# A change to a kernel

A Trainium2 kernel in raw Bass. Each change is traced through the code before it is run; then its result is given, and at the end why.

## The inputs

From the reference program:

~~~python
kernel_name = 'mk_decoder_preln_d1_seqx_r8_bbc4b0'
~~~

The reference program's inputs, by name, type and shape:

~~~text
x: float32 [4, 256, 256]
ctx_2048: float32 [4, 256, 256]
L0_attn_Wq: float32 [256, 2048]
L0_attn_Wk: float32 [256, 2048]
L0_attn_Wv: float32 [256, 2048]
L0_attn_Wo: float32 [2048, 256]
L0_attn_bo: float32 [256]
L0_ffn_gate_weight: float32 [64, 256]
L0_ffn_Wg: float32 [64, 176, 256]
L0_ffn_Wu: float32 [64, 176, 256]
L0_ffn_Wd: float32 [64, 256, 176]
L0_ffn_Sg: float32 [352, 256]
L0_ffn_Su: float32 [352, 256]
L0_ffn_Sd: float32 [256, 352]
~~~

## The kernel

This version passes the check below. Parts that the changes do not touch are left out, as marked.

~~~python
from contextlib import ExitStack
import concourse.bass as bass
from concourse import mybir
ALU = mybir.AluOpType
ACT = mybir.ActivationFunctionType
AX = mybir.AxisListType
F32 = mybir.dt.float32
F32R = mybir.dt.float32r
BF16 = mybir.dt.bfloat16
I32 = mybir.dt.int32
U32 = mybir.dt.uint32
P = 128
QUAD = 32
ALL = slice(None)
BANK = 512
EPS = 1e-5
FLOOR = 1e-6
B, S, D = 4, 256, 256
T = B * S
TILES = T // P
KT = D // P
INNER = 2048
HEAD = 64
GROUP = 512
GROUPS = INNER // GROUP
PAIRS = GROUP // P
TB = S // P
XH = 8
XD = D // XH
XSCALE = 1.0 / float(XD) ** 0.5
E = 64
NG = 8
TOPG = 3
TOPK = 6
CAP = 96
M = 176
MH = M // 2
MHP = 96
MS = 352
MSP = MS // MH
RING = 8
PRING = 4
PAD_E = E + RING
Y_ROWS = T * TOPK
VALS = 6
PAD_V = PAD_E + CAP // VALS
class Chain:
    def __init__(self, eng, sem):
        self.eng, self.sem, self.n, self.off = eng, sem, 0, None
    def link(self, ins):
        ins.then_inc(self.sem, 1)
        self.n += 1
        self.eng.wait_ge(self.sem, self.n if self.off is None else self.off + self.n)
    def enter(self, i, first, per):
        self.off, self.per = (i - first) * per, per
    def leave(self, turns):
        self.off = None
        self.n += (turns - 1) * self.per
def at_least(eng, sem, value):
    if not isinstance(value, int) or value > 0:
        eng.wait_ge(sem, value)
def one(t, i):
    if isinstance(i, int):
        return t[:, i, :]
    return t[:, bass.ds(i, 1), :].rearrange("p a n -> p (a n)")
def col(t, i):
    return t[:, i:i + 1] if isinstance(i, int) else t[:, bass.ds(i, 1)]
def decoder_layer(nc, x_in, ctx_in, wq_in, wk_in, wv_in, wo_in, bo_in, gate_in, wgu_in, wd_in, sgu_in, sd_in, out):
    ctx = ExitStack()
    with ctx:
        def sb(name, shape, dt=F32):
            return ctx.enter_context(nc.sbuf_tensor(name, shape, dt))
        def sem(name):
            return ctx.enter_context(nc.semaphore(name))
        h_rows = nc.dram_tensor("h_rows", (T, D), F32, kind="Internal").ap()
        y_rows = nc.dram_tensor("y_rows", (Y_ROWS + E, D), F32, kind="Internal").ap()
        ps = ctx.enter_context(nc.psum_tensor("ps", [P, 8, BANK], F32))
# ... lines 78 to 82 left out
        iota_c = sb("iota_c", [P, CAP], BF16)
        zeros = sb("zeros", [P, TOPK * D // 2])
        slot_is_own = sb("slot_is_own", [CAP, 1])
        slot_is_last = sb("slot_is_last", [CAP, 1])
        dst_base = sb("dst_base", [CAP, PAD_E])
        eps_t = sb("eps_t", [P, 1])
        bo_row = sb("bo_row", [1, D])
        x_s = sb("x_s", [P, TILES, D])
        xn_s = sb("xn_s", [P, TILES, D])
        stats = sb("stats", [P, TILES, 6])
        mv = sb("mv", [P, TILES, 2])
        std = sb("std", [P, TILES])
        rstd = sb("rstd", [P, TILES])
        ctx_s = sb("ctx_s", [P, B, KT * D])
        gate_s = sb("gate_s", [P, KT, E])
        sgu_s = sb("sgu_s", [P, KT, 2 * MS])
        sd_s = sb("sd_s", [MHP, MSP, D])
        wgu_s = sb("wgu_s", [P, RING, KT * 2 * M])
        wd_s = sb("wd_s", [MHP, RING, 2 * D])
        slot_of = sb("slot_of", [P, TILES, PAD_E])
        vals = sb("vals", [P, TILES, PAD_V, VALS], BF16)
        sh_h = sb("sh_h", [P, 2, MSP, MHP])
        he = sb("he", [CAP, 2, 2, MHP])
        attention_memory = ExitStack()
        ctx.enter_context(attention_memory)
        def sa(name, shape, dt=F32):
            return attention_memory.enter_context(nc.sbuf_tensor(name, shape, dt))
        PART = KT * GROUP
        w_raw = sa("w_raw", [P, 4, PART])
        w_hi = sa("w_hi", [P, 4, PART], F32R)
        w_lo = sa("w_lo", [P, 4, PART], F32R)
        xT_hi = sa("xT_hi", [P, KT, T], F32R)
# ... lines 115 to 141 left out
        g8 = sb("g8", [P, TILES, 8])
        gi8 = sb("gi8", [P, TILES, 8], U32)
        gif = sb("gif", [P, TILES, 8])
        gm = sb("gm", [P, TILES, NG])
        gt = sb("gt", [P, TILES, NG])
        v8 = sb("v8", [P, TILES, 8])
        i8 = sb("i8", [P, TILES, 8], U32)
        i8f = sb("i8f", [P, TILES, 8])
        hT_j = sb("hT_j", [P, 2, KT, P])
        sh_s = sb("sh_s", [P, 2, MS])
        sh_T = sb("sh_T", [MHP, 2, MSP, P])
        ohs = sb("ohs", [P, RING, TILES, CAP], BF16)
        row_of = sb("row_of", [CAP, 1])
        dst_f = sb("dst_f", [CAP, PAD_E])
        src_now = sb("src_now", [CAP, RING], I32)
        dst_now = sb("dst_now", [CAP, RING], I32)
        w_sum = sb("w_sum", [CAP, 1])
        tab = sb("tab", [CAP, VALS])
        w_slot = sb("w_slot", [CAP, PAD_E])
        xe = sb("xe", [CAP, RING, D])
        oe = sb("oe", [CAP, RING, D])
        xeT = sb("xeT", [P, 2, KT, CAP])
        he_a = sb("he_a", [CAP, 2, M])
        heT = sb("heT", [MHP, 2, 2, CAP])
        y_t = [sb(f"y_t{i}", [P, TOPK * D]) for i in range(2)]
        ysum = sb("ysum", [P, 2, D])
        over_s = sb("over_s", [E, D])
        names = """x_loaded bo_loaded ctx_loaded gate_loaded sgu_loaded sd_loaded
            consts zeros_ready y_zeroed dve_step pool_step act_step
            var_ready std_ready xn_ready xT_made xT_moved bo_spread bo_added
# ... lines 172 to 175 left out
            hT_staged sh_gu_made sh_silu sh_mult shT_made shT_moved sh_made sh_added
            vals_ready oh_ready tab_made tab_moved xeT_made xeT_moved gu_made silu_done he_ready heT_made heT_moved
            oe_made oe_moved over_made out_ready out_stored over_loaded""".split()
        s = {n: sem(n) for n in names}
        wgu_loaded = [sem(f"wgu_loaded{i}") for i in range(RING)]
        wd_loaded = [sem(f"wd_loaded{i}") for i in range(RING)]
        gathered = [sem(f"gathered{i}") for i in range(RING)]
        scattered = [sem(f"scattered{i}") for i in range(RING)]
        y_loaded = [sem(f"y_loaded{i}") for i in range(2)]
        w_loaded = [sem(f"w_loaded{n}") for n in "qkvo"]
        block = ctx.enter_context(nc.Block())
        TURNS = E // RING
        PJ = [0, 1]
        KV = 2
        HO = 4
        AT = 6
        AO = 7
        SB = [0, 1, 2, 3]
        TB_ = 4
        AV = [5, 6]
        VT = 7
        PROJ = [("q", h, p) for h in range(2) for p in range(PAIRS)]
        PROJ += [(what, b, t) for b in range(B) for what in "kv" for t in range(TB)]
        NPROJ = len(PROJ)
        NQ = 2 * PAIRS
        WQ, WK, WV, WO = range(4)
        def w_split(g, part):
            return g * 4 + part + 1
        def part_free(eng, g, part):
            if part == WQ:
                at_least(eng, s["projected"], (g - 1) * NPROJ + NQ)
            elif part in (WK, WV):
                at_least(eng, s["projected"], g * NPROJ)
            else:
                at_least(eng, s["attn_made"], g * B * TB)
        @block.sync
        def _(sp):
# ... lines 213 to 215 left out
            def load_group(g):
                cols = slice(g * GROUP, (g + 1) * GROUP) if isinstance(g, int) else bass.ds(g * GROUP, GROUP)
                for part, src in enumerate((wq_in, wk_in, wv_in)):
                    at_least(sp, s["w_lo_ready"], w_split(g - 1, part))
                    sp.dma_start(w_raw[:, part, :].rearrange("p (k n) -> p k n", k=KT),
                                 src[:, cols].rearrange("(k p) n -> p k n", p=P)).then_inc(w_loaded[part], 16)
                at_least(sp, s["w_lo_ready"], w_split(g - 1, WO))
                sp.dma_start(w_raw[:, WO, :].rearrange("p (k n) -> p k n", k=PAIRS),
                             wo_in[cols, :].rearrange("(k p) n -> p k n", p=P)).then_inc(w_loaded[WO], 16)
# ... lines 225 to 232 left out
            for j in range(TILES):
                for i in range(2):
                    rows = P * TOPK // 2
                    sp.dma_start(y_rows[(2 * j + i) * rows:(2 * j + i + 1) * rows, :].rearrange("(p k) n -> p (k n)", p=P),
                                 zeros[:, :]).then_inc(s["y_zeroed"], 16)
            def load_expert(e, turn, i, before):
                if before:
                    sp.wait_ge(s["gu_made"], e - RING + 1)
                sp.dma_start(wgu_s[:, i, :], wgu_in[e] if isinstance(e, int) else
                             wgu_in[bass.ds(e, 1)].rearrange("a p n -> (a p) n")).then_inc(wgu_loaded[i], 16)
                if before:
                    sp.wait_ge(s["oe_made"], e - RING + 1)
                sp.dma_start(wd_s[0:MH, i, :], wd_in[e] if isinstance(e, int) else
                             wd_in[bass.ds(e, 1)].rearrange("a p n -> (a p) n")).then_inc(wd_loaded[i], 16)
            for i in range(RING):
                load_expert(i, 0, i, False)
# ... lines 249 to 259 left out
            for j in range(TILES):
                if j >= 2:
                    sp.wait_ge(s["out_ready"], j - 1)
                sp.dma_start(y_t[j % 2][:, :], y_rows[j * P * TOPK:(j + 1) * P * TOPK, :].rearrange(
                    "(p k) n -> p (k n)", k=TOPK)).then_inc(y_loaded[j % 2], 16)
                if j >= 1:
                    sp.wait_ge(s["out_ready"], j)
# ... lines 267 to 271 left out
        def _(pool):
# ... lines 273 to 281 left out
            def split(g, part):
                pool.wait_ge(s["w_hi_ready"], w_split(g, part))
                pool.tensor_tensor(w_lo[:, part, :], w_raw[:, part, :], w_hi[:, part, :].bitcast(F32),
                                   ALU.subtract).then_inc(s["w_lo_ready"], 1)
# ... lines 286 to 298 left out
            pool.iota(iota_c[:, :], pattern=[[1, CAP]], base=0, channel_multiplier=0,
                      allow_small_or_imprecise_dtypes=True).then_inc(s["consts"], 1)
            link(pool.memset(slot_is_own[:, :], 1.0))
            pool.affine_select(out=slot_is_own[:, :], in_=slot_is_own[:, :], compare_op=ALU.not_equal, fill=0.0,
                               base=-(CAP - 1), pattern=[[0, 1]], channel_multiplier=1).then_inc(s["consts"], 1)
            link(pool.memset(slot_is_last[:, :], 1.0))
            pool.affine_select(out=slot_is_last[:, :], in_=slot_is_last[:, :], compare_op=ALU.is_equal, fill=0.0,
                               base=-(CAP - 1), pattern=[[0, 1]], channel_multiplier=1).then_inc(s["consts"], 1)
            link(pool.iota(dst_base[:, :], pattern=[[1, PAD_E]], base=Y_ROWS, channel_multiplier=0,
                           allow_small_or_imprecise_dtypes=True))
            pool.affine_select(out=dst_base[:, :], in_=dst_base[:, :], compare_op=ALU.is_equal, fill=-1.0,
                               base=-(CAP - 1), pattern=[[0, PAD_E]], channel_multiplier=1).then_inc(s["consts"], 1)
            link(pool.memset(vals[:, :, :, :], 0.0))
            pool.iota(vals[:, :, 0:E, 0], pattern=[[0, TILES], [0, E]], base=0, channel_multiplier=1,
                      allow_small_or_imprecise_dtypes=True).then_inc(s["consts"], 1)
            pool.iota(vals[:, :, 0:E, 1], pattern=[[P, TILES], [0, E]], base=0, channel_multiplier=0,
                      allow_small_or_imprecise_dtypes=True).then_inc(s["consts"], 1)
            pool.memset(slot_of[:, :, :], -1.0).then_inc(s["consts"], 1)
            with pool.Fori(1, GROUPS) as g:
                for part in range(4):
                    split(g, part)
            def cross(b):
                at_least(pool, s["s_made"], b * XH)
                at_least(pool, s["vT_made"], b)
                pool.wait_ge(s["ctx_loaded"], 16)
                pool.wait_ge(s["attn_added"], GROUPS * B)
                pool.tensor_copy(ctx_b[:, :, :].rearrange("p k n -> p (k n)"), one(ctx_s, b)).then_inc(s["ctx_staged"], 1)
                for h in range(XH):
                    pool.wait_ge(s["rcp_done"], b * XH + h + 1)
                    i = h % PRING
                    inverse = prs[:, i, :].rearrange("p (m a) -> p m a", a=1).broadcast_to([P, 2, D])
                    pool.tensor_tensor(p_s[:, i, :, :], p_s[:, i, :, :], inverse, ALU.mult).then_inc(s["p_normed"], 1)
            cross(0)
            with pool.Fori(1, B) as b:
                cross(b)
            def stage_tokens(j0):
                for i in range(2):
                    at_least(pool, s["sh_gu_made"], j0 + i - 1)
                    pool.wait_ge(s["xT_moved"], TILES)
                    src = (xnT[:, :, (j0 + i) * P:(j0 + i + 1) * P] if isinstance(j0, int)
                           else xnT[:, :, bass.ds((j0 + i) * P, P)])
                    pool.tensor_copy(hT_j[:, i, :, :], src).then_inc(s["hT_staged"], 1)
            stage_tokens(0)
            with pool.Fori(1, TILES // 2) as half:
                stage_tokens(half * 2)
            bound = pool.alloc_register()
            def gather(e, turn, i):
                pool.wait_ge(s["tab_moved"], e + 1)
                at_least(pool, s["xeT_made"], e - RING + 1)
                pool.wait_ge(s["h_stored"], 16 * TILES)
                pool.reg_add(bound, pool.zero_reg, T - 1)
                pool.indirect_dma_start(xe[:, i, :], None, h_rows, bass.IndirectOffsetOnAxis(ap=src_now[:, i:i + 1], axis=0),
                                        bounds_check=bound, oob_is_err=False).then_inc(gathered[i], 16)
            def scatter(e, i):
                pool.wait_ge(s["oe_moved"], e + 1)
                pool.wait_ge(s["y_zeroed"], 32 * TILES)
                pool.reg_add(bound, pool.zero_reg, Y_ROWS + E - 1)
                pool.indirect_dma_start(y_rows, bass.IndirectOffsetOnAxis(ap=dst_now[:, i:i + 1], axis=0), oe[:, i, :], None,
                                        bounds_check=bound, oob_is_err=False).then_inc(scattered[i], 16)
            for e in range(RING):
                gather(e, 0, e)
            def turn(r, last=False):
                for i in range(RING):
                    scatter(r * RING + i, i)
                    if not last:
                        gather(r * RING + i + RING, r + 1, i)
            turn(0)
            with pool.Fori(1, TURNS - 1) as r:
                turn(r)
            turn(TURNS - 1, True)
        @block.scalar
        def _(act):
            def root(n):
                act.wait_ge(s["var_ready"], n)
                nc.scalar.activation(std[:, :], mv[:, :, 1], ACT.Sqrt, bias=eps_t[:, 0:1]).then_inc(s["std_ready"], 1)
            def move_transposed(first, to):
                for c in range(TILES // 2):
                    act.wait_ge(s["xT_made"], first + c + 1)
                    nc.scalar.copy(to[:, :, 2 * c * P:(2 * c + 2) * P].rearrange("p k (i n) -> p k i n", i=2),
                                   ps[:, c, :].rearrange("p (i k n) -> p k i n", i=2, k=KT)).then_inc(s["xT_moved"], 1)
            def split(g, part):
                act.wait_ge(w_loaded[part], g * 16 + 16)
                part_free(act, g, part)
                nc.scalar.copy(w_hi[:, part, :], w_raw[:, part, :]).then_inc(s["w_hi_ready"], 1)
# ... lines 383 to 386 left out
            def high_heads(N, t):
                act.wait_ge(s["aT_made"], N * TB + t + 1)
                at_least(act, s["attn_made"], (N - 1) * TB + t + 1)
                nc.scalar.copy(aT_hi[:, :, t * P:(t + 1) * P],
                               ps[:, AT, :].rearrange("p (a n) -> p a n", a=PAIRS)).then_inc(s["aT_hi_ready"], 1)
            def move_projection(g, n):
# ... lines 393 to 405 left out
                ins.then_inc(s["proj_moved"], 1)
            def attend(g, first=False, last=False):
                for n in range(NPROJ):
                    move_projection(g, n)
                    if n in (2, 3) and not first:
                        high_heads(g * B - 1, n - 2)
                    if n == NQ - 1:
                        for part in (WK, WV, WO):
                            split(g, part)
                    if n >= NQ + 2 * TB and (n - NQ) % (2 * TB) >= TB:
                        high_heads(g * B + (n - NQ) // (2 * TB) - 1, (n - NQ) % TB)
                    if n == NQ + 4 * TB - 1 and not last:
                        split(g + 1, WQ)
# ... lines 419 to 425 left out
            def cross(b):
                act.wait_ge(s["vT_made"], b + 1)
                at_least(act, s["av_made"], b * XH)
                nc.scalar.copy(vT_s[:, :, :], ps[:, VT, :].rearrange("p (k n) -> p k n", k=KT)).then_inc(s["vT_moved"], 1)
                for h in range(XH):
                    act.wait_ge(s["max_ready"], b * XH + h + 1)
                    at_least(act, s["t_made"], b * XH + h - PRING + 1)
                    for m in range(2):
                        ins = nc.scalar.activation(p_s[:, h % PRING, m, :], ps[:, SB[h % 4], m * D:(m + 1) * D], ACT.Exp,
                                                   bias=nmx[:, h % PRING, m:m + 1], scale=XSCALE,
                                                   accum_out=psm[:, h % PRING, m:m + 1])
                    ins.then_inc(s["exp_done"], 1)
# ... lines 438 to 444 left out
            def shared(j0):
                for i in range(2):
                    act.wait_ge(s["sh_gu_made"], j0 + i + 1)
                    at_least(act, s["sh_mult"], j0 + i - 1)
                    nc.scalar.activation(sh_s[:, i, :], ps[:, 0, 0:MS], ACT.Silu).then_inc(s["sh_silu"], 1)
                    act.wait_ge(s["shT_made"], j0 + i + 1)
                    at_least(act, s["sh_made"], j0 + i - 1)
                    nc.scalar.copy(sh_T[:, i, :, :], ps[0:MHP, 2, :].rearrange("p (k n) -> p k n", k=MSP)).then_inc(s["shT_moved"], 1)
# ... lines 453 to 457 left out
            def silu(e, i):
                act.wait_ge(s["gu_made"], e + 1)
                at_least(act, s["he_ready"], e - 1)
                nc.scalar.activation(he_a[:, i % 2, :], ps[0:CAP, i % 2, 0:M], ACT.Silu).then_inc(s["silu_done"], 1)
            def move_heT(e, i):
                act.wait_ge(s["heT_made"], e + 1)
                at_least(act, s["oe_made"], e - 1)
                nc.scalar.copy(heT[:, i % 2, :, :], ps[0:MHP, 3, 0:2 * CAP].rearrange("p (k n) -> p k n", k=2)).then_inc(s["heT_moved"], 1)
            def move_oe(e, turn, i):
                act.wait_ge(s["oe_made"], e + 1)
                if not isinstance(turn, int) or turn > 0:
                    act.wait_ge(scattered[i], turn * 16)
                nc.scalar.copy(dst_now[:, i:i + 1], col(dst_f, e))
                nc.scalar.mul(oe[:, i, :], ps[0:CAP, 4 + i % 2, 0:D], col(w_slot, e)).then_inc(s["oe_moved"], 1)
            silu(0, 0)
            silu(1, 1)
            move_heT(0, 0)
            def turn(r, last=False):
                for i in range(RING):
                    e = r * RING + i
                    if not last or i < RING - 2:
                        silu(e + 2, i)
                    if not last or i < RING - 1:
                        move_heT(e + 1, i + 1)
                    move_oe(e, r, i)
# ... lines 483 to 487 left out
        def _(dve):
            chain = Chain(dve, s["dve_step"])
            link = chain.link
            def flat(t):
                return t[:, :, :].rearrange("p a n -> p (a n)")
# ... lines 493 to 518 left out
            nc.vector.tensor_tensor(x_s[:, :, :], x_s[:, :, :],
                                    ps[:, 7, 0:D].rearrange("p (a n) -> p a n", a=1).broadcast_to([P, TILES, D]),
                                    ALU.add).then_inc(s["bo_added"], 1)
            dve.wait_ge(s["bo_added"], 1)
            def lay_kv(N):
                dve.wait_ge(s["kv_made"], N + 1)
                at_least(dve, s["heads_made"], N * TB)
                kv = ps[:, KV:KV + 2, :].rearrange("p a (c n) -> p (a c) n", c=2)
                for h in range(2):
                    r = slice(h * HEAD, (h + 1) * HEAD)
                    ins = nc.vector.tensor_copy(kv_s[r, :, h, :], kv[r, :, h * (HEAD + 1):(h + 1) * (HEAD + 1)])
                ins.then_inc(s["kv_laid"], 1)
# ... lines 531 to 544 left out
            def low_heads(N, t):
                dve.wait_ge(s["aT_hi_ready"], N * TB + t + 1)
                cols = slice(t * P, (t + 1) * P)
                nc.vector.tensor_tensor(aT_lo[:, :, cols], ps[:, AT, :].rearrange("p (a n) -> p a n", a=PAIRS),
                                        aT_hi[:, :, cols].bitcast(F32), ALU.subtract).then_inc(s["aT_lo_ready"], 1)
            def add_attention(N, b):
                dve.wait_ge(s["attn_made"], (N + 1) * TB)
                xs = x_s[:, 2 * b:2 * b + 2, :].rearrange("p a n -> p (a n)")
                at_least(dve, s["attn_added"], N)
                nc.vector.tensor_tensor(xs, xs, ps[:, AO, :], ALU.add).then_inc(s["attn_added"], 1)
            def finish(N, b, lay_next):
                for t in range(TB):
                    norm_heads(N, t)
                for t in range(TB):
                    low_heads(N, t)
                if lay_next:
                    lay_kv(N + 1)
                add_attention(N, b)
            def attend(g, first=False):
                if not first:
                    finish(g * B - 1, B - 1, False)
                lay_kv(g * B)
                for b in range(B - 1):
                    finish(g * B + b, b, True)
# ... lines 569 to 574 left out
            def add_cross(b, half):
                dve.wait_ge(s["av_made"], b * XH + 4 * half + 4)
                dve.wait_ge(s["q_ready"], b + 1)
                xs = one(x_s, b * 2 + half)
                nc.vector.tensor_tensor(xs, xs, ps[:, AV[half], 0:D], ALU.add).then_inc(s["av_added"], 1)
            def cross(b):
                at_least(dve, s["s_made"], b * XH)
# ... lines 582 to 586 left out
                for h in range(XH + 3):
                    if h < XH:
# ... lines 589 to 593 left out
                        nc.vector.tensor_scalar(nmx[:, h % PRING, :], mx[:, h % PRING, :], -XSCALE, None,
                                                ALU.mult).then_inc(s["max_ready"], 1)
                    if 1 <= h <= XH:
                        i = (h - 1) % PRING
# ... lines 598 to 619 left out
            def spread(t):
                return t.rearrange("p (j a) -> p j a", a=1).broadcast_to(wide)
# ... lines 622 to 637 left out
            for n in range(TOPG):
                chosen = gif[:, :, n:n + 1].broadcast_to([P, TILES, NG])
                link(nc.vector.tensor_tensor((gt if n else gm)[:, :, :], groups, chosen, ALU.is_equal))
                if n:
                    link(nc.vector.tensor_tensor(gm[:, :, :], gm[:, :, :], gt[:, :, :], ALU.add))
            link(nc.vector.tensor_tensor(flat(tmp).rearrange("p (c n) -> p c n", n=E // NG),
                                         flat(sc).rearrange("p (c n) -> p c n", n=E // NG),
                                         flat(gm).rearrange("p (c a) -> p c a", a=1).broadcast_to([P, TILES * NG, E // NG]),
                                         ALU.mult))
            for j in range(TILES):
                ins = nc.vector.max(v8[:, j, :], tmp[:, j, :])
# ... lines 649 to 653 left out
            experts = iota_e[:, :].rearrange("p (a n) -> p a n", a=1).broadcast_to(wide)
            for n in range(TOPK):
                chosen = i8f[:, :, n:n + 1].broadcast_to(wide)
                if n == 0:
                    link(nc.vector.tensor_tensor(rank1[:, :, :], experts, chosen, ALU.is_equal))
                    continue
                link(nc.vector.tensor_tensor(oh[:, :, :], experts, chosen, ALU.is_equal))
                link(nc.vector.scalar_tensor_tensor(out=rank1[:, :, :], in0=oh[:, :, :], scalar=float(n + 1),
                                                    in1=rank1[:, :, :], op0=ALU.mult, op1=ALU.add))
            nc.vector.tensor_scalar(mask_b[:, :, :], rank1[:, :, :], 0.0, None, ALU.is_gt).then_inc(s["mask_ready"], 1)
            link(nc.vector.tensor_scalar(mask[:, :, :], rank1[:, :, :], 0.0, None, ALU.is_gt))
            link(nc.vector.tensor_tensor(w_te[:, :, :], tmp[:, :, :], mask[:, :, :], ALU.mult))
            nc.vector.tensor_copy(vals[:, :, 0:E, 2], rank1[:, :, :])
            link(nc.vector.tensor_copy(vals[:, :, 0:E, 3], w_te[:, :, :]))
# ... lines 668 to 671 left out
            dve.wait_ge(s["pos_made"], 1)
            link(nc.vector.tensor_scalar(cnt1[:, :], ps[:, 6, 0:E], -1.0, None, ALU.add))
            link(nc.vector.tensor_copy(flat(pos), ps[:, 5, :]))
            last_one = cnt1[:, :].rearrange("p (a n) -> p a n", a=1).broadcast_to(wide)
            link(nc.vector.tensor_tensor(ra[:, :, :], pos[:, :, :], last_one, ALU.is_equal))
            link(nc.vector.scalar_tensor_tensor(out=rb[:, :, :], in0=pos[:, :, :], scalar=float(CAP - 1), in1=ra[:, :, :],
                                                op0=ALU.is_lt, op1=ALU.max))
            link(nc.vector.tensor_tensor(rb[:, :, :], rb[:, :, :], mask[:, :, :], ALU.mult))
            link(nc.vector.tensor_scalar(ra[:, :, :], pos[:, :, :], float(CAP - 1), 1.0, ALU.min, ALU.add))
            link(nc.vector.tensor_tensor(ra[:, :, :], ra[:, :, :], rb[:, :, :], ALU.mult))
            link(nc.vector.tensor_scalar(slot_of[:, :, 0:E], ra[:, :, :], -1.0, None, ALU.add))
            nc.vector.scalar_tensor_tensor(out=w_over[:, :, :], in0=pos[:, :, :], scalar=float(CAP - 1),
                                           in1=w_te[:, :, :], op0=ALU.is_ge, op1=ALU.mult).then_inc(s["over_ready"], 1)
            def one_hot(e, i):
                at_least(dve, s["tab_made"], e - RING + 1)
                slots = (slot_of[:, :, e:e + 1] if isinstance(e, int) else slot_of[:, :, bass.ds(e, 1)])
                nc.vector.tensor_tensor(ohs[:, i % RING, :, :], slots.broadcast_to([P, TILES, CAP]),
                                        iota_c[:, :].rearrange("p (a n) -> p a n", a=1).broadcast_to([P, TILES, CAP]),
                                        ALU.is_equal).then_inc(s["oh_ready"], 1)
            def tables(e, i):
                dve.wait_ge(s["tab_made"], e + 1)
                at_least(dve, s["xeT_made"], e - RING + 1)
                link(nc.vector.tensor_copy(tab[:, :], ps[0:CAP, 6, 0:VALS]))
                link(nc.vector.tensor_tensor(src_now[:, i:i + 1], tab[:, 0:1], tab[:, 1:2], ALU.add))
                link(nc.vector.tensor_reduce(w_sum[:, :], tab[:, 3:6], AX.X, ALU.add))
                nc.vector.tensor_scalar(col(w_slot, e), w_sum[:, :], slot_is_own[:, 0:1], slot_is_last[:, 0:1],
                                        ALU.mult, ALU.add)
                link(nc.vector.scalar_tensor_tensor(out=row_of[:, :], in0=src_now[:, i:i + 1], scalar=float(TOPK),
                                                    in1=tab[:, 2:3], op0=ALU.mult, op1=ALU.add))
                nc.vector.tensor_scalar(col(dst_f, e), row_of[:, :], slot_is_own[:, 0:1], col(dst_base, e),
                                        ALU.mult, ALU.add).then_inc(s["tab_moved"], 1)
            def move_xeT(e, i):
                dve.wait_ge(s["xeT_made"], e + 1)
                at_least(dve, s["gu_made"], e - 1)
                nc.vector.tensor_copy(xeT[:, i % 2, :, :].rearrange("p k n -> p (k n)"),
                                      ps[:, 2, 0:KT * CAP]).then_inc(s["xeT_moved"], 1)
            def mult(e, i):
                dve.wait_ge(s["silu_done"], e + 1)
                at_least(dve, s["heT_made"], e - 1)
                nc.vector.tensor_tensor(he[:, i % 2, :, 0:MH], he_a[:, i % 2, :].rearrange("p (k n) -> p k n", k=2),
                                        ps[0:CAP, i % 2, M:2 * M].rearrange("p (k n) -> p k n", k=2),
                                        ALU.mult).then_inc(s["he_ready"], 1)
            def shared(j0):
                for i in range(2):
                    dve.wait_ge(s["sh_silu"], j0 + i + 1)
                    at_least(dve, s["shT_made"], j0 + i - 1)
                    nc.vector.tensor_tensor(sh_h[:, i, :, 0:MH], sh_s[:, i, :].rearrange("p (k n) -> p k n", k=MSP),
                                            ps[:, 1, 0:MS].rearrange("p (k n) -> p k n", k=MSP), ALU.mult).then_inc(s["sh_mult"], 1)
                    dve.wait_ge(s["sh_made"], j0 + i + 1)
                    xs = one(x_s, j0 + i)
                    nc.vector.tensor_tensor(xs, xs, ps[:, 3, 0:D], ALU.add).then_inc(s["sh_added"], 1)
            shared(0)
            with dve.Fori(1, TILES // 2) as half:
                shared(half * 2)
            dve.wait_ge(s["dve_step"], chain.n)
            def next_tables(first, end):
                for e in range(first, end):
                    one_hot(e + 1, e + 1)
                    tables(e, e)
            one_hot(0, 0)
            next_tables(0, RING // 2)
            move_xeT(0, 0)
            move_xeT(1, 1)
            mult(0, 0)
            next_tables(RING // 2, RING // 2 + 2)
            move_xeT(2, 0)
            mult(1, 1)
            next_tables(RING // 2 + 2, RING)
            def turn(r, last=False):
                for i in range(RING):
                    e = r * RING + i
                    if not last or i < RING - 2:
                        mult(e + 2, i)
                    if not last or i < RING - 3:
                        move_xeT(e + 3, i + 3)
                    if not last:
                        tables(e + RING, i)
                        one_hot(e + RING + 1, i + 1)
            before = chain.n
            turn(0)
            with dve.Fori(1, TURNS - 1) as r:
                chain.enter(r, 1, chain.n - before)
                turn(r)
            chain.leave(TURNS - 2)
            turn(TURNS - 1, True)
            dve.wait_ge(s["sh_added"], TILES)
            for j in range(TILES):
                dve.wait_ge(y_loaded[j % 2], 16 * (j // 2 + 1))
                link(nc.vector.tensor_reduce(ysum[:, j % 2, :], y_t[j % 2][:, :].rearrange("p (k n) -> p n k", k=TOPK), AX.X, ALU.add))
                link(nc.vector.tensor_tensor(x_s[:, j, :], x_s[:, j, :], ysum[:, j % 2, :], ALU.add))
                dve.wait_ge(s["over_made"], j + 1)
                nc.vector.tensor_tensor(x_s[:, j, :], x_s[:, j, :], ps[:, j % 4, 0:D], ALU.add).then_inc(s["out_ready"], 1)
        @block.tensor
        def _(pe):
            def transpose_all(first, ready):
                pe.wait_ge(s["xn_ready"], ready)
                for c in range(TILES // 2):
                    for i in range(2):
                        for k in range(KT):
                            q = i * KT + k
                            ins = pe.transpose(ps[:, c, q * P:(q + 1) * P], xn_s[:, 2 * c + i, k * P:(k + 1) * P], ident[:, :])
                    ins.then_inc(s["xT_made"], 1)
# ... lines 774 to 779 left out
            def exact(bank, pairs):
                n = 0
                for (l_hi, l_lo), (r_hi, r_lo) in pairs:
                    for lhsT, rhs in ((l_hi, r_hi), (l_hi, r_lo), (l_lo, r_hi)):
                        ins = pe.matmul(bank, lhsT, rhs, start=(n == 0), stop=(n == 3 * len(pairs) - 1))
                        n += 1
                return ins
            def parts(hi, lo, *at):
                return hi[at], lo[at]
            def project(g, n):
                what, b, t = PROJ[n]
# ... lines 791 to 796 left out
                for k in range(KT):
                    if what == "q":
                        lhsT = parts(w_hi, w_lo, ALL, WQ, slice(k * GROUP + t * P, k * GROUP + (t + 1) * P))
                        rhs = parts(xT_hi, xT_lo, ALL, k, slice(b * GROUP, (b + 1) * GROUP))
                    else:
                        lhsT = parts(xT_hi, xT_lo, ALL, k, slice((TB * b + t) * P, (TB * b + t + 1) * P))
                        rhs = parts(w_hi, w_lo, ALL, WK if what == "k" else WV, slice(k * GROUP, (k + 1) * GROUP))
                    pairs.append((lhsT, rhs))
                exact(ps[:, PJ[n % 2], :], pairs).then_inc(s["projected"], 1)
            def keys_values(g, b):
                pe.wait_ge(s["proj_moved"], g * NPROJ + NQ + (b + 1) * 2 * TB)
                at_least(pe, s["kv_laid"], g * B + b)
                for p in range(PAIRS):
                    for t in range(TB):
                        ins = pe.matmul(ps[:, KV + p // 2, (p % 2) * D:(p % 2) * D + 2 * (HEAD + 1)],
                                        k_s[:, t, p * P:(p + 1) * P], v_s[:, t, 2 * p:2 * p + 2, :].rearrange("p a n -> p (a n)"),
                                        start=(t == 0), stop=(t == TB - 1))
                ins.then_inc(s["kv_made"], 1)
            def heads(N, b, t):
                if t == 0:
                    pe.wait_ge(s["kv_laid"], N + 1)
                at_least(pe, s["heads_normed"], N * TB + t)
                for p in range(PAIRS):
                    w = 2 * (HEAD + 1)
                    ins = pe.matmul(ps[:, HO + p // 2, (p % 2) * w:(p % 2 + 1) * w], qT[:, p, (b * TB + t) * P:(b * TB + t + 1) * P],
                                    kv_s[:, p, :, :].rearrange("p a n -> p (a n)"), start=True, stop=True)
                ins.then_inc(s["heads_made"], 1)
            def transpose_heads(N, t):
                pe.wait_ge(s["heads_normed"], N * TB + t + 1)
                at_least(pe, s["aT_lo_ready"], N * TB + t)
                for p in range(PAIRS):
                    ins = pe.transpose(ps[:, AT, p * P:(p + 1) * P], a_s[:, t, 2 * p:2 * p + 2, :].rearrange("p a n -> p (a n)"),
                                       ident[:, :])
                ins.then_inc(s["aT_made"], 1)
            def attention_out(g, N, b, t):
                pe.wait_ge(s["aT_lo_ready"], N * TB + t + 1)
                if t == 0:
                    at_least(pe, s["attn_added"], N)
                    if b == 0:
                        pe.wait_ge(s["w_lo_ready"], w_split(g, WO))
                exact(ps[:, AO, t * D:(t + 1) * D],
                      [(parts(aT_hi, aT_lo, ALL, p, slice(t * P, (t + 1) * P)),
                        parts(w_hi, w_lo, ALL, WO, slice(p * D, (p + 1) * D))) for p in range(PAIRS)]).then_inc(s["attn_made"], 1)
            def attend(g, first=False):
                N, b = g * B - 1, B - 1
# ... lines 842 to 853 left out
                for b in range(B - 1):
                    N = g * B + b
# ... lines 856 to 928 left out
            for j in range(TILES):
                for i in range(j + 1):
                    pe.matmul(ps[:, 5, j * E:(j + 1) * E], (before_b if i == j else ones_b)[:, :], mask_b[:, i, :],
                              start=(i == 0), stop=(i == j))
            for i in range(TILES):
# ... lines 934 to 941 left out
            def shared(j0):
                for i in range(2):
                    pe.wait_ge(s["hT_staged"], j0 + i + 1)
                    at_least(pe, s["sh_mult"], j0 + i)
                    for half in range(2):
                        for k in range(KT):
                            ins = pe.matmul(ps[:, half, 0:MS], hT_j[:, i, k, :], sgu_s[:, k, half * MS:(half + 1) * MS],
                                            start=(k == 0), stop=(k == KT - 1))
                    ins.then_inc(s["sh_gu_made"], 1)
                    pe.wait_ge(s["sh_mult"], j0 + i + 1)
                    at_least(pe, s["shT_moved"], j0 + i)
                    for k in range(MSP):
                        ins = pe.transpose(ps[0:MHP, 2, k * P:(k + 1) * P], sh_h[:, i, k, :], ident[:, :])
                    ins.then_inc(s["shT_made"], 1)
                    pe.wait_ge(s["shT_moved"], j0 + i + 1)
                    at_least(pe, s["sh_added"], j0 + i)
                    for k in range(MSP):
                        ins = pe.matmul(ps[:, 3, 0:D], sh_T[:, i, k, :], sd_s[:, k, :], start=(k == 0), stop=(k == MSP - 1))
                    ins.then_inc(s["sh_made"], 1)
            shared(0)
            with pe.Fori(1, TILES // 2) as half:
                shared(half * 2)
            pe.wait_ge(s["sh_added"], TILES)
            pe.wait_ge(s["overT_moved"], 1)
            pe.wait_ge(s["vals_ready"], 1)
            WIDE = CAP // VALS
            def table(e, i):
                pe.wait_ge(s["oh_ready"], e + 1)
                at_least(pe, s["tab_moved"], e)
                for j in range(TILES):
                    v = vals[:, j, e:e + WIDE, :] if isinstance(e, int) else vals[:, j, bass.ds(e, WIDE), :]
                    ins = pe.matmul(ps[0:CAP, 6, 0:WIDE * VALS], ohs[:, i % RING, j, :], v.rearrange("p a n -> p (a n)"), start=(j == 0), stop=(j == TILES - 1))
                ins.then_inc(s["tab_made"], 1)
            def transpose_tokens(e, turn, i):
                pe.wait_ge(gathered[i % RING], turn * 16 + 16)
                at_least(pe, s["xeT_moved"], e)
                for k in range(KT):
                    ins = pe.transpose(ps[:, 2, k * CAP:(k + 1) * CAP], xe[:, i % RING, k * P:(k + 1) * P], ident[0:CAP, 0:CAP])
                ins.then_inc(s["xeT_made"], 1)
            def gate_up(e, turn, i):
                pe.wait_ge(wgu_loaded[i % RING], turn * 16 + 16)
                pe.wait_ge(s["xeT_moved"], e + 1)
                at_least(pe, s["he_ready"], e - 1)
                for k in range(KT):
                    ins = pe.matmul(ps[0:CAP, i % 2, 0:2 * M], xeT[:, i % 2, k, :], wgu_s[:, i % RING, k * 2 * M:(k + 1) * 2 * M],
                                    start=(k == 0), stop=(k == KT - 1))
                ins.then_inc(s["gu_made"], 1)
            def transpose_hidden(e, i):
                pe.wait_ge(s["he_ready"], e + 1)
                at_least(pe, s["heT_moved"], e)
                for k in range(2):
                    ins = pe.transpose(ps[0:MHP, 3, k * CAP:(k + 1) * CAP], he[:, i % 2, k, :], ident[0:CAP, 0:CAP])
                ins.then_inc(s["heT_made"], 1)
            def down(e, turn, i):
                pe.wait_ge(wd_loaded[i % RING], turn * 16 + 16)
                pe.wait_ge(s["heT_moved"], e + 1)
                at_least(pe, s["oe_moved"], e - 1)
                for k in range(2):
                    ins = pe.matmul(ps[0:CAP, 4 + i % 2, 0:D], heT[:, i % 2, k, :], wd_s[:, i % RING, k * D:(k + 1) * D],
                                    start=(k == 0), stop=(k == 1))
                ins.then_inc(s["oe_made"], 1)
            for e in range(RING // 2):
                table(e, e)
            transpose_tokens(0, 0, 0)
            transpose_tokens(1, 0, 1)
            gate_up(0, 0, 0)
            for e in range(RING // 2, RING // 2 + 2):
                table(e, e)
            transpose_tokens(2, 0, 2)
            gate_up(1, 0, 1)
            transpose_hidden(0, 0)
            for e in range(RING // 2 + 2, RING):
                table(e, e)
            def turn(r, last=False):
                for i in range(RING):
                    e = r * RING + i
                    if not last or i < RING - 2:
                        gate_up(e + 2, r + (i + 2) // RING, i + 2)
                    if not last or i < RING - 1:
                        transpose_hidden(e + 1, i + 1)
                    down(e, r, i)
                    if not last or i < RING - 3:
                        transpose_tokens(e + 3, r + (i + 3) // RING, i + 3)
                    if not last:
                        table(e + RING, i)
            turn(0)
            with pe.Fori(1, TURNS - 1) as r:
                turn(r)
            turn(TURNS - 1, True)
            pe.wait_ge(s["over_loaded"], 16)
            pe.wait_ge(s["oe_moved"], E)
            for j in range(TILES):
                at_least(pe, s["out_ready"], j - 3)
                pe.matmul(ps[:, j % 4, 0:D], w_overT[:, j * P:(j + 1) * P], over_s[:, :], start=True, stop=True).then_inc(s["over_made"], 1)
def kernel(x, ctx_2048, L0_attn_Wq, L0_attn_Wk, L0_attn_Wv, L0_attn_Wo, L0_attn_bo, L0_ffn_gate_weight,
           L0_ffn_Wg, L0_ffn_Wu, L0_ffn_Wd, L0_ffn_Sg, L0_ffn_Su, L0_ffn_Sd):
    import numpy as np
    import concourse.bacc as bacc
    from concourse.bass_utils import run_bass_kernel_spmd
    def by_rows(w):
        return np.ascontiguousarray(np.asarray(w).T.reshape(KT, P, -1).transpose(1, 0, 2))
    gu = np.concatenate([np.asarray(L0_ffn_Wg), np.asarray(L0_ffn_Wu)], axis=1)
    arrays = {
# ... lines 1045 to 1059 left out
    args = [nc.dram_tensor(k, v.shape, mybir.dt.from_np(v.dtype), kind="ExternalInput").ap() for k, v in arrays.items()]
    args.append(nc.dram_tensor("out", (T, D), F32, kind="ExternalOutput").ap())
    decoder_layer(nc, *args)
    r = run_bass_kernel_spmd(nc, [arrays], core_ids=[0])
    return r.results[0]["out"].reshape(B, S, D)
~~~

## The check

Each version is built for the chip and then run in the instruction-level simulator with its race detector on. The run must end, and the outputs must be finite and agree with the reference within bounds. A version can fail by a data race, a semaphore race, a deadlock, NaN or inf, wrong values, a read of memory that it has not written, or a refusal by the build. The simulator fills memory that was never written with NaN and refuses most reads of bytes that still belong to an earlier tile.

## Change 1, to the kernel above

~~~diff
--- before.py
+++ after.py
@@ -99,7 +99,7 @@
         sd_s = sb("sd_s", [MHP, MSP, D])
         wgu_s = sb("wgu_s", [P, RING, KT * 2 * M])
         wd_s = sb("wd_s", [MHP, RING, 2 * D])
-        slot_of = sb("slot_of", [P, TILES, PAD_E])
+        slot_of = sb("slot_of", [P, TILES, PAD_E], BF16)
         vals = sb("vals", [P, TILES, PAD_V, VALS], BF16)
         sh_h = sb("sh_h", [P, 2, MSP, MHP])
         he = sb("he", [CAP, 2, 2, MHP])
@@ -151,12 +151,12 @@
         sh_s = sb("sh_s", [P, 2, MS])
         sh_T = sb("sh_T", [MHP, 2, MSP, P])
         ohs = sb("ohs", [P, RING, TILES, CAP], BF16)
-        row_of = sb("row_of", [CAP, 1])
+        row_of = sb("row_of", [CAP, 2])
         dst_f = sb("dst_f", [CAP, PAD_E])
         src_now = sb("src_now", [CAP, RING], I32)
         dst_now = sb("dst_now", [CAP, RING], I32)
-        w_sum = sb("w_sum", [CAP, 1])
-        tab = sb("tab", [CAP, VALS])
+        w_sum = sb("w_sum", [CAP, 2])
+        tab = sb("tab", [CAP, 2, VALS])
         w_slot = sb("w_slot", [CAP, PAD_E])
         xe = sb("xe", [CAP, RING, D])
         oe = sb("oe", [CAP, RING, D])
@@ -185,6 +185,7 @@
         w_loaded = [sem(f"w_loaded{n}") for n in "qkvo"]
         block = ctx.enter_context(nc.Block())
         TURNS = E // RING
+        WIDE = CAP // VALS
         PJ = [0, 1]
         KV = 2
         HO = 4
@@ -194,6 +195,7 @@
         TB_ = 4
         AV = [5, 6]
         VT = 7
+        TAB = [6, 7]
         PROJ = [("q", h, p) for h in range(2) for p in range(PAIRS)]
         PROJ += [(what, b, t) for b in range(B) for what in "kv" for t in range(TB)]
         NPROJ = len(PROJ)
@@ -343,7 +345,7 @@
                 stage_tokens(half * 2)
             bound = pool.alloc_register()
             def gather(e, turn, i):
-                pool.wait_ge(s["tab_moved"], e + 1)
+                pool.wait_ge(s["tab_moved"], turn * (RING // 2) + i // 2 + 1)
                 at_least(pool, s["xeT_made"], e - RING + 1)
                 pool.wait_ge(s["h_stored"], 16 * TILES)
                 pool.reg_add(bound, pool.zero_reg, T - 1)
@@ -689,17 +691,19 @@
                                         iota_c[:, :].rearrange("p (a n) -> p a n", a=1).broadcast_to([P, TILES, CAP]),
                                         ALU.is_equal).then_inc(s["oh_ready"], 1)
             def tables(e, i):
-                dve.wait_ge(s["tab_made"], e + 1)
-                at_least(dve, s["xeT_made"], e - RING + 1)
-                link(nc.vector.tensor_copy(tab[:, :], ps[0:CAP, 6, 0:VALS]))
-                link(nc.vector.tensor_tensor(src_now[:, i:i + 1], tab[:, 0:1], tab[:, 1:2], ALU.add))
-                link(nc.vector.tensor_reduce(w_sum[:, :], tab[:, 3:6], AX.X, ALU.add))
-                nc.vector.tensor_scalar(col(w_slot, e), w_sum[:, :], slot_is_own[:, 0:1], slot_is_last[:, 0:1],
+                dve.wait_ge(s["tab_made"], e + 2)
+                at_least(dve, s["xeT_made"], e - RING + 2)
+                two = slice(e, e + 2) if isinstance(e, int) else bass.ds(e, 2)
+                link(nc.vector.tensor_copy(tab[:, :, :], ps[0:CAP, TAB[i // 2 % 2], 0:2 * WIDE * VALS].rearrange(
+                    "p (a n) -> p a n", a=2)[:, :, 0:VALS]))
+                link(nc.vector.tensor_tensor(src_now[:, i:i + 2], tab[:, :, 0], tab[:, :, 1], ALU.add))
+                link(nc.vector.tensor_reduce(w_sum[:, :], tab[:, :, 3:6], AX.X, ALU.add))
+                nc.vector.tensor_scalar(w_slot[:, two], w_sum[:, :], slot_is_own[:, 0:1], slot_is_last[:, 0:1],
                                         ALU.mult, ALU.add)
-                link(nc.vector.scalar_tensor_tensor(out=row_of[:, :], in0=src_now[:, i:i + 1], scalar=float(TOPK),
-                                                    in1=tab[:, 2:3], op0=ALU.mult, op1=ALU.add))
-                nc.vector.tensor_scalar(col(dst_f, e), row_of[:, :], slot_is_own[:, 0:1], col(dst_base, e),
-                                        ALU.mult, ALU.add).then_inc(s["tab_moved"], 1)
+                link(nc.vector.scalar_tensor_tensor(out=row_of[:, :], in0=src_now[:, i:i + 2], scalar=float(TOPK),
+                                                    in1=tab[:, :, 2], op0=ALU.mult, op1=ALU.add))
+                nc.vector.scalar_tensor_tensor(out=dst_f[:, two], in0=row_of[:, :], scalar=slot_is_own[:, 0:1],
+                                               in1=dst_base[:, two], op0=ALU.mult, op1=ALU.add).then_inc(s["tab_moved"], 1)
             def move_xeT(e, i):
                 dve.wait_ge(s["xeT_made"], e + 1)
                 at_least(dve, s["gu_made"], e - 1)
@@ -725,8 +729,9 @@
                 shared(half * 2)
             dve.wait_ge(s["dve_step"], chain.n)
             def next_tables(first, end):
-                for e in range(first, end):
+                for e in range(first, end, 2):
                     one_hot(e + 1, e + 1)
+                    one_hot(e + 2, e + 2)
                     tables(e, e)
             one_hot(0, 0)
             next_tables(0, RING // 2)
@@ -745,7 +750,8 @@
                     if not last or i < RING - 3:
                         move_xeT(e + 3, i + 3)
                     if not last:
-                        tables(e + RING, i)
+                        if i % 2 == 1:
+                            tables(e + RING - 1, i - 1)
                         one_hot(e + RING + 1, i + 1)
             before = chain.n
             turn(0)
@@ -964,66 +970,82 @@
             pe.wait_ge(s["sh_added"], TILES)
             pe.wait_ge(s["overT_moved"], 1)
             pe.wait_ge(s["vals_ready"], 1)
-            WIDE = CAP // VALS
-            def table(e, i):
-                pe.wait_ge(s["oh_ready"], e + 1)
-                at_least(pe, s["tab_moved"], e)
-                for j in range(TILES):
+            def table(e, i, turn, parts=range(TILES)):
+                for j in parts:
+                    if j == 0:
+                        pe.wait_ge(s["oh_ready"], e + 1)
+                        at_least(pe, s["tab_moved"], turn * (RING // 2) + i // 2 - 1)
                     v = vals[:, j, e:e + WIDE, :] if isinstance(e, int) else vals[:, j, bass.ds(e, WIDE), :]
-                    ins = pe.matmul(ps[0:CAP, 6, 0:WIDE * VALS], ohs[:, i % RING, j, :], v.rearrange("p a n -> p (a n)"), start=(j == 0), stop=(j == TILES - 1))
-                ins.then_inc(s["tab_made"], 1)
-            def transpose_tokens(e, turn, i):
+                    q = i % 2 * WIDE * VALS
+                    ins = pe.matmul(ps[0:CAP, TAB[i // 2 % 2], q:q + WIDE * VALS], ohs[:, i % RING, j, :], v.rearrange("p a n -> p (a n)"),
+                                    start=(j == 0), stop=(j == TILES - 1))
+                    if j == TILES - 1:
+                        ins.then_inc(s["tab_made"], 1)
+            def no_table(k):
+                pass
+            def transpose_tokens(e, turn, i, beside=no_table):
                 pe.wait_ge(gathered[i % RING], turn * 16 + 16)
                 at_least(pe, s["xeT_moved"], e)
                 for k in range(KT):
                     ins = pe.transpose(ps[:, 2, k * CAP:(k + 1) * CAP], xe[:, i % RING, k * P:(k + 1) * P], ident[0:CAP, 0:CAP])
-                ins.then_inc(s["xeT_made"], 1)
-            def gate_up(e, turn, i):
+                    if k == KT - 1:
+                        ins.then_inc(s["xeT_made"], 1)
+                    beside(k)
+            def gate_up(e, turn, i, beside=no_table):
                 pe.wait_ge(wgu_loaded[i % RING], turn * 16 + 16)
                 pe.wait_ge(s["xeT_moved"], e + 1)
                 at_least(pe, s["he_ready"], e - 1)
                 for k in range(KT):
                     ins = pe.matmul(ps[0:CAP, i % 2, 0:2 * M], xeT[:, i % 2, k, :], wgu_s[:, i % RING, k * 2 * M:(k + 1) * 2 * M],
                                     start=(k == 0), stop=(k == KT - 1))
-                ins.then_inc(s["gu_made"], 1)
-            def transpose_hidden(e, i):
+                    if k == KT - 1:
+                        ins.then_inc(s["gu_made"], 1)
+                    beside(k)
+            def transpose_hidden(e, i, beside=no_table):
                 pe.wait_ge(s["he_ready"], e + 1)
                 at_least(pe, s["heT_moved"], e)
                 for k in range(2):
                     ins = pe.transpose(ps[0:MHP, 3, k * CAP:(k + 1) * CAP], he[:, i % 2, k, :], ident[0:CAP, 0:CAP])
-                ins.then_inc(s["heT_made"], 1)
-            def down(e, turn, i):
+                    if k == 1:
+                        ins.then_inc(s["heT_made"], 1)
+                    beside(k)
+            def down(e, turn, i, beside=no_table):
                 pe.wait_ge(wd_loaded[i % RING], turn * 16 + 16)
                 pe.wait_ge(s["heT_moved"], e + 1)
                 at_least(pe, s["oe_moved"], e - 1)
                 for k in range(2):
                     ins = pe.matmul(ps[0:CAP, 4 + i % 2, 0:D], heT[:, i % 2, k, :], wd_s[:, i % RING, k * D:(k + 1) * D],
                                     start=(k == 0), stop=(k == 1))
-                ins.then_inc(s["oe_made"], 1)
+                    if k == 1:
+                        ins.then_inc(s["oe_made"], 1)
+                    beside(k)
             for e in range(RING // 2):
-                table(e, e)
+                table(e, e, 0)
             transpose_tokens(0, 0, 0)
             transpose_tokens(1, 0, 1)
             gate_up(0, 0, 0)
             for e in range(RING // 2, RING // 2 + 2):
-                table(e, e)
+                table(e, e, 0)
             transpose_tokens(2, 0, 2)
             gate_up(1, 0, 1)
             transpose_hidden(0, 0)
             for e in range(RING // 2 + 2, RING):
-                table(e, e)
+                table(e, e, 0)
+            TABLE_PARTS = [[(0, 1), (2, 3)], [(4, 5), (6, 7)]]
+            def beside(step, r, i, last):
+                if last:
+                    return no_table
+                return lambda k: table((r + 1) * RING + i, i, r + 1, TABLE_PARTS[step][k])
             def turn(r, last=False):
                 for i in range(RING):
                     e = r * RING + i
                     if not last or i < RING - 2:
-                        gate_up(e + 2, r + (i + 2) // RING, i + 2)
+                        gate_up(e + 2, r + (i + 2) // RING, i + 2, beside(0, r, i, last))
                     if not last or i < RING - 1:
                         transpose_hidden(e + 1, i + 1)
-                    down(e, r, i)
+                    down(e, r, i, beside(1, r, i, last))
                     if not last or i < RING - 3:
                         transpose_tokens(e + 3, r + (i + 3) // RING, i + 3)
-                    if not last:
-                        table(e + RING, i)
             turn(0)
             with pe.Fori(1, TURNS - 1) as r:
                 turn(r)
~~~

### Trace

1. The hunks in order.
- `slot_of` becomes BF16.
- `row_of` and `w_sum` become [96, 2]; `tab` becomes [96, 2, 6].
- `WIDE = 16` moves up; `TAB = [6, 7]` is new.
- Pool `gather` waits `tab_moved >= turn*4 + i//2 + 1`.
- DVE `tables` handles experts e and e+1 from bank `TAB[i//2%2]`, with one `tab_moved` increment per pair.
- `next_tables` steps by 2 with two `one_hot` calls; the DVE `turn` calls `tables(e+7, i-1)` at odd i only.
- PE `table` writes columns `q:q+96` of bank 6 or 7, waits `tab_moved >= turn*4 + i//2 - 1`, and is cut into parts placed inside `gate_up` (j 0..3) and `down` (j 4..7).

2. Does BF16 hold `slot_of`? Its values are -1..95, exact in bf16. The writers are `pool.memset(..., -1.0)` and the DVE `tensor_scalar`, both into SBUF. Columns 64..71 keep -1, and `one_hot(64)` at the end of turn 6 reads column 64.

3. Counts. Pair m is experts 2m, 2m+1; `tab_moved` reaches m+1 after it. `gather(e)` has e = 8*turn + i, so it waits e//2 + 1: gather(0) 1, gather(7) 4, gather(8) 5, gather(63) 32. The DVE issues 4 pairs in the prologue and 4 per turn for turns 0..6, 32 in all. PE `table(e)` waits m-1, meaning pair m-2, the previous reader of the same bank, is done: table(4) waits 1, table(8) waits 3, table(63) waits 30. `tables` waits `tab_made >= e+2`, both groups finished. The chain has four links per call, 16 per turn, equal in turn 0 and the loop, so `chain.n - before` is the right period.

4. Bank collision or lost written-bits? While the DVE reads pair m's bank, the PE can write only pair m+1, in the other bank; pair m+2 is held by `tab_moved >= m+1`. Within a bank, group e ends at j=7 in `down` of step i, and group e+1 starts in `gate_up` of step i+1. Its `start=True` clears bits after group e has closed. The Trainium skill, PSUM — Partial Sum Buffer, states that this clears bits, not data, over one bank only, and that matmuls complete in program order. The interleaved groups use banks 0/1, 4/5 and 3, never 6 or 7. The read view is columns 0:192 split in two, taking 0:6 and 96:102, both written.

5. Bank 7 is new here. The printed earlier users are `bo_added`, AO and VT; their DVE readers precede `sh_added`, and the ACT reader precedes ACT's `shared`, which `sh_added >= TILES` follows. Lines 934 to 941 and 453 to 457 are left out; the PE waits `overT_moved` and `vals_ready` before any table.

6. Prologue deadlock? DVE: one_hot(0,1,2), tables(0) needs `tab_made` 2; PE table 0 and 1 need `oh_ready` 1 and 2. Then one_hot(3,4), tables(2) needs 4, met by PE tables 2 and 3. PE tables 4, 5 need one_hot(5), issued after `mult(0)`, which needs gate_up(0), issued earlier on PE. Tables 6, 7 need one_hot(7), after `mult(1)`, likewise met. one_hot(8) waits `tab_made >= 1`, so slot 0 is free. `oh_ready` is 9 at the end.

7. Steady deadlock? PE step e: gate_up(e+2) with table(e+8) j0..3, heT(e+1), down(e) with j4..7, xT(e+3). Table j0 needs one_hot(e+8), issued at the end of DVE step e-1, behind move_xeT(e+2) (PE step e-1) and, for odd e-1, tables(e+6) needing `tab_made >= e+8`, set in PE step e-1. heT(e+1) needs mult(e+1) from DVE step e-1. xT(e+3) needs gather(e+3), needing its pair, made in DVE step e-5 or e-4, and issued on Pool after scatter(e-5). Every wait points backward; table(63) completes in step 55 and turn 7 has `no_table`.

8. `ohs` reuse: one_hot(e) waits `tab_made >= e-7`, so group e-8 has finished with slot e%8. Closed.

9. `src_now` overwritten under a gather? tables(e) writes columns i and i+1, last read by gather(e-8) and gather(e-7). It waits `xeT_made >= e-6`, so transpose(e-7) is done, and each transpose waited on its `gathered` semaphore. For tables(8): `xeT_made >= 2` covers gathers 0 and 1. The gather's read follows `tab_moved`, incremented after the linked write.

10. `w_slot` and `dst_f` read by ACT `move_oe(e)`: it waits `oe_made >= e+1`, which descends from gather(e), which waited `tab_moved` for the pair. The register-indexed reads `col(w_slot, e)` go against DVE writes of columns e+7, e+8, disjoint bytes.

11. Same-engine hazards on the DVE. The `w_slot` instruction reads `w_sum` after its link and carries no increment; the linked `row_of` instruction follows it, and the wait on that link precedes all later work. The last instruction reads `row_of` after its link and increments `tab_moved`, which the DVE does not wait on directly. The next `row_of` write comes in the next `tables`, behind three links of later DVE instructions; ScalarE, VectorE and GpSimdE queues are strict FIFO by the same PSUM page. The next `tab` write follows the link on the last `tab` reader. In the prologue one_hot(1) and one_hot(2) write different slots.

12. Operands. The copy takes one PSUM input, fp32 to fp32 SBUF. `tab[:, :, 0]` is [96, 2] with step 6, `src_now[:, i:i+2]` is [96, 2]; the reduce of [96, 2, 3] over X gives [96, 2]. The final `scalar_tensor_tensor` has two SBUF tensors and a pointer scalar, all starting at partition 0, and computes `row_of*own + dst_base`, as before. `in1=dst_base[:, two]` and `out=dst_f[:, two]` use a register offset inside `Fori`; the highest is 62:64 of 72 columns. On PE, `(r+1)*RING+i` feeds `bass.ds(e, WIDE)`, highest 63+16 = 79 of 88. Waits are positive in every loop trip: r=0 gives 3 at i=0. How many registers the eight separate dynamic slices per table need is not stated; the Trainium skill does not say, and the count of such matmuls per turn is unchanged at 64.

13. After the loop the overflow matmuls use banks 0..3, untouched by the change. `oe_made` and `gu_made` stay on the last matmul of their groups.

14. No count disagrees and no wait cycle was found. The riskiest new access is the PE writing bank 6 or 7 while the DVE copies from the other, closed by `at_least(pe, s["tab_moved"], turn * (RING // 2) + i // 2 - 1)` and `dve.wait_ge(s["tab_made"], e + 2)`. The remaining risk lies in a builder refusal or an unprinted user of bank 7. The version should pass.

Verdict before the run: it passes the check (chance of passing: 80 in 100).

### Result

The version passed the check.

## Why change 1 passed

A near version failed with a data race:

~~~text
PsumBankConflict: PSUM bank conflict (core 0): PE WRITE(ps) and the earlier DVE READ(ps) both use PSUM bank 6, partitions 0-31, and nothing orders them: the earlier instruction is DVE instruction #487 and engine PE is only synchronized with DVE instructions through #486.
Prior Instruction I-2392 : DVE TensorCopy wait:S[tab_made]>=2 out=[dt.float32@tab_set:[[12, 96], [1, 12]]] in=[dt.float32@ps_set+3072:[[4096, 96], [96, 2], [1, 6]]]  update:S[dve_step]++1
[cut]
~~~

From that version to this one:

~~~diff
--- before.py
+++ after.py
@@ -187,5 +187,4 @@
         TURNS = E // RING
         WIDE = CAP // VALS
-        TAB = 4
         PJ = [0, 1]
         KV = 2
@@ -197,4 +196,5 @@
         AV = [5, 6]
         VT = 7
+        TAB = [6, 7]
         PROJ = [("q", h, p) for h in range(2) for p in range(PAIRS)]
         PROJ += [(what, b, t) for b in range(B) for what in "kv" for t in range(TB)]
@@ -695,6 +695,5 @@
                 at_least(dve, s["xeT_made"], e - RING + 2)
                 two = slice(e, e + 2) if isinstance(e, int) else bass.ds(e, 2)
-                q = i % TAB * WIDE * VALS
-                link(nc.vector.tensor_copy(tab[:, :, :], ps[0:CAP, 6, q:q + 2 * WIDE * VALS].rearrange(
+                link(nc.vector.tensor_copy(tab[:, :, :], ps[0:CAP, TAB[i // 2 % 2], 0:2 * WIDE * VALS].rearrange(
                     "p (a n) -> p a n", a=2)[:, :, 0:VALS]))
                 link(nc.vector.tensor_tensor(src_now[:, i:i + 2], tab[:, :, 0], tab[:, :, 1], ALU.add))
@@ -976,8 +975,8 @@
                     if j == 0:
                         pe.wait_ge(s["oh_ready"], e + 1)
-                        at_least(pe, s["tab_moved"], turn * (RING // 2) + i // 2 - TAB // 2 + 1)
+                        at_least(pe, s["tab_moved"], turn * (RING // 2) + i // 2 - 1)
                     v = vals[:, j, e:e + WIDE, :] if isinstance(e, int) else vals[:, j, bass.ds(e, WIDE), :]
-                    q = i % TAB * WIDE * VALS
-                    ins = pe.matmul(ps[0:CAP, 6, q:q + WIDE * VALS], ohs[:, i % RING, j, :], v.rearrange("p a n -> p (a n)"),
+                    q = i % 2 * WIDE * VALS
+                    ins = pe.matmul(ps[0:CAP, TAB[i // 2 % 2], q:q + WIDE * VALS], ohs[:, i % RING, j, :], v.rearrange("p a n -> p (a n)"),
                                     start=(j == 0), stop=(j == TILES - 1))
                     if j == TILES - 1:
~~~

The riskiest place is the PSUM that `table` writes while `tables` copies out of it. The PE wait `turn * (RING // 2) + i // 2 - 1` holds pair m only until pair m-2 is read, so the PE may write pair m+1 while the DVE copies pair m.

In the near version `TAB = 4` gave the same value (`- TAB // 2 + 1` is -1), but all four tables shared bank 6, at columns 0, 96, 192 and 288. The message names the DVE copy that waits `tab_made>=2`, at offset 3072 (bank 6 × 512), which is `tables(0)`. The PE is synchronized through DVE instruction #486, the one just before that copy, which in program order is `one_hot(2)`; the unordered PE write is therefore `table(2)`, at columns 192:288, whose `tab_moved` wait value 0 `at_least` drops. The columns are disjoint, yet the Trainium skill, PSUM — Partial Sum Buffer, states that two engines on one bank and quadrant collide whatever the addresses; the message agrees.

`TAB = [6, 7]` with `TAB[i // 2 % 2]` sends pair m+1 to the other bank, and the wait then orders exactly the previous reader of the same bank: `table(4)` waits for 1, after `tables(0)`. The original kernel used bank 6 alone and was protected by `at_least(pe, s["tab_moved"], e)`, which held each table until the previous copy ended. No chip run is shown.

The trace in hindsight. Step 4 decided it, with the wait values of step 3: pair m+1 lies in the other bank and pair m+2 waits for `tab_moved >= m+1`. Step 4 is right that the work interleaved with a table uses banks 0/1, 4/5 and 3; the turn's `transpose_tokens` writes bank 2 after the table's group has closed, and none of these is 6 or 7. Step 5 rested on left-out lines for bank 7, and step 12 left registers open. The pass settles both for the builder and the simulator.

To carry over. When a change lets TensorE run one batch ahead of the VectorE copy out of PSUM, check that the batch being written lies in a different bank from the one being read, and that the wait reaches the previous reader of that same bank; disjoint columns of one bank and quadrant do not separate them.
